# A change to a kernel

A Trainium2 kernel in raw Bass for eight cores. Each change is traced through the code before it is run; then its result is given, and at the end why.

## The inputs

From the reference program:

~~~python
kernel_name = 'mk_sandwich_d1_jaxref_1024_6cb6ac'
def setup_inputs(seed: int = 0):
    np.random.seed(seed)
    _w = jnp.asarray
    def _L0_attn_setup():
        import jax, jax.numpy as jnp
        import numpy as np
        EMB, HEADS, HIDDEN = (1024, 16, 64)
        BS, N = (2, 2048)
        key = jax.random.key(seed)
        ks = jax.random.split(key, 7)
        s_in = 1.0 / np.sqrt(EMB)
        s_u = 1.0 / np.sqrt(HEADS * HIDDEN)
        return {'x': jax.random.normal(ks[0], (BS, N, EMB), dtype=jnp.float32), 'w_q': jax.random.uniform(ks[1], (EMB, HEADS * HIDDEN), jnp.float32, -s_in, s_in), 'w_k': jax.random.uniform(ks[2], (EMB, HEADS * HIDDEN), jnp.float32, -s_in, s_in), 'w_v': jax.random.uniform(ks[3], (EMB, HEADS * HIDDEN), jnp.float32, -s_in, s_in), 'w_u': jax.random.uniform(ks[4], (HEADS * HIDDEN, EMB), jnp.float32, -s_u, s_u), 'b_u': jax.random.uniform(ks[5], (EMB,), jnp.float32, -s_u, s_u)}
    _L0_attn_in = _L0_attn_setup()
    def _L0_ffn_setup():
        import jax, jax.numpy as jnp
        import numpy as np
        from jax import lax
        T, B, I, M, O = (256, 64, 1024, 1024, 1024)
        def _xavier(key, shape):
            fan_out, fan_in = shape
            limit = float(np.sqrt(6.0 / (fan_in + fan_out)))
            return jax.random.uniform(key, shape, jnp.float32, -limit, limit)
        key = jax.random.key(seed)
        ks = jax.random.split(key, 9)
        x = jax.random.normal(ks[0], (T, B, I), jnp.float32)
        return {'x': x, 'wf': _xavier(ks[1], (M, I)), 'uf': _xavier(ks[2], (M, M)), 'bf': jnp.zeros((M,), jnp.float32), 'wi': _xavier(ks[3], (M, I)), 'ui': _xavier(ks[4], (M, M)), 'bi': jnp.zeros((M,), jnp.float32), 'wc': _xavier(ks[5], (M, I)), 'uc': _xavier(ks[6], (M, M)), 'bc': jnp.zeros((M,), jnp.float32), 'wo': _xavier(ks[7], (O, I)), 'uo': _xavier(ks[8], (O, M)), 'bo': jnp.zeros((O,), jnp.float32), 'in_c': jnp.zeros((M,), jnp.float32)}
    _L0_ffn_in = _L0_ffn_setup()
    _d = {
        "L0_attn_x": _L0_attn_in["x"],
        "L0_attn_w_q": _L0_attn_in["w_q"],
        "L0_attn_w_k": _L0_attn_in["w_k"],
        "L0_attn_w_v": _L0_attn_in["w_v"],
        "L0_attn_w_u": _L0_attn_in["w_u"],
        "L0_attn_b_u": _L0_attn_in["b_u"],
        "L0_ffn_wf": _L0_ffn_in["wf"],
        "L0_ffn_uf": _L0_ffn_in["uf"],
        "L0_ffn_bf": _L0_ffn_in["bf"],
        "L0_ffn_wi": _L0_ffn_in["wi"],
        "L0_ffn_ui": _L0_ffn_in["ui"],
        "L0_ffn_bi": _L0_ffn_in["bi"],
        "L0_ffn_wc": _L0_ffn_in["wc"],
        "L0_ffn_uc": _L0_ffn_in["uc"],
        "L0_ffn_bc": _L0_ffn_in["bc"],
        "L0_ffn_wo": _L0_ffn_in["wo"],
        "L0_ffn_uo": _L0_ffn_in["uo"],
        "L0_ffn_bo": _L0_ffn_in["bo"],
        "L0_ffn_in_c": _L0_ffn_in["in_c"],
    }
    _x0 = _d["L0_attn_x"]
    _d["L0_attn_x"] = jax.random.normal(jax.random.fold_in(jax.random.key(seed), 1), (16, 2048, 1024), dtype=_x0.dtype)
    del _x0
    return _d
~~~

## The kernel

This version passes the check below. Parts that the changes do not touch are left out, as marked.

~~~python
import numpy as np
import ml_dtypes
import concourse.bass as bass
import concourse.mybir as mybir
from concourse.bass_utils import run_bass_kernel_spmd
F32 = mybir.dt.float32
BF16 = mybir.dt.bfloat16
I32 = mybir.dt.int32
AF = mybir.ActivationFunctionType
ALU = mybir.AluOpType
NCORES = 8
SEQ = 2048
D = 1024
NB = 16
NT = 16
# ... lines 16 to 19 left out
KVS = 64 * NB
LAG = 2
NZ = 16 * NB
NEX = 3
U0 = KVS - 16
UGAP = 10
UPRE = 3
END = U0 + UGAP * UPRE + 6
NU = 2 * NT
NF = 8 * NT
NL2 = 4
FORDER = [15, 14, 13, 12] + list(range(12))
FGROUPS = [(4 * g, 4) for g in range(7)] + [(28, 2), (30, 2)]
FFN = ("wu", "wf", "wi", "wc", "uf", "ui", "uc", "uo", "wo")
def sub3(a, off, d1, d2):
    return bass.AP(a.tensor, a.offset + off, [[a.ap[0][0], a.ap[0][1]], d1, d2])
def build_program():
# ... lines 37 to 39 left out
    def din(name, shape, dt=F32):
        return nc.dram_tensor(name, shape, dt, kind="ExternalInput").ap()
# ... lines 42 to 47 stand in the diff
    wv_d = din("wv", [4, 128, 2048])
    bu_d = din("bu", [1, D])
    ffn_d = {n: din(n, [128, 8192]) for n in FFN}
    bgate_d = din("bgate", [128, 24])
    inc_d = din("in_c", [128, 8])
# ... lines 53 to 58 stand in the diff
    x1d = dint("x1d", [NT, NQ, D], F32)
    ln2 = dint("ln2", [NT, 128, 2048], BF16)
    top = [16512]
    def at(name, cols, dt, off=None, parts=128):
        size = cols * (2 if dt == BF16 else 4)
        if off is None:
            off = top[0]
            top[0] += (size + 31) // 32 * 32
        return nc.alloc_sbuf_tensor_at(name, [parts, cols], dt, offset=off, align_bytes=32).ap()
# ... lines 68 to 70 left out
    lnf = [at("lnf0", 16384, BF16)]
# ... lines 72 to 74 left out
    wb = [at(f"wb{i}", 6144, BF16) for i in range(2)]
    o_kf = here()
    kf = [at(f"kf{i}", 4096, BF16) for i in range(2)]
# ... lines 78 to 80 left out
    ex = [at(f"ex{i}", 1024, BF16) for i in range(NEX)]
    o_qb = here()
    qb = [at(f"qb{i}", 1024, BF16) for i in range(2)]
# ... lines 84 to 86 left out
    o_cuo = here()
    top[0] += 4096
    o_xs = here()
    xs = [at(f"xs{i}", 1024, F32) for i in range(4)]
    o_lnb = here()
    lnb = [at(f"lnb{i}", 1024, BF16) for i in range(4)]
    identb = at("identb", 128, BF16)
    ones1 = at("ones1", 128, BF16)
# ... lines 95 to 102 stand in the diff
    nw = [[at(f"nw{p}_{i}", 4, F32) for i in range(3)] for p in range(2)]
    ubn = [at(f"ubn{i}", 12, F32) for i in range(2)]
# ... lines 105 to 122 left out
    oft = [at(f"oft{i}", 2048, BF16, o_kf + 4096 * i) for i in range(2)]
    l2 = [at("l2_0", 2048, BF16, o_va), at("l2_1", 2048, BF16, o_va + 4096),
          at("l2_2", 2048, BF16, o_kf + 8192), at("l2_3", 2048, BF16, o_kf + 12288)]
    l2x = [at(f"l2x_{i}", 2048, BF16, o_va + 8320 + 4096 * i) for i in range(2)]
    cc = at("cc", 2048, F32, o_w + 16384)
# ... lines 128 to 133 stand in the diff
    bu_row = at("bu_row", 1024, BF16, o_lnb + 4096)
    bo_row = at("bo_row", 1024, BF16, o_lnb + 6144)
# ... lines 136 to 139 left out
    with ctx:
        E = ctx.enter_context
        def sem(name):
            return E(nc.semaphore(name))
# ... lines 144 to 164 stand in the diff
        s_k = sem("s_k")
        s_kev = sem("s_kev")
        s_v = sem("s_v")
        s_vev = sem("s_vev")
        s_s = sem("s_s")
        s_exp = sem("s_exp")
        s_msk = sem("s_msk")
        s_av = sem("s_av")
# ... lines 173 to 179 stand in the diff
        s_um = sem("s_um")
        s_lm = sem("s_lm")
        s_xsh = sem("s_xsh")
        s_x1 = sem("s_x1")
# ... lines 184 to 190 stand in the diff
        s_gg = sem("s_gg")
# ... lines 192 to 206 left out
        blk = E(nc.Block())
# ... lines 208 to 225 stand in the diff
                sp.dma_start(out=wb[u % 2], in_=wscr[u % 4]).then_inc(s_w[u % 2], 16)
            def store_nrm(a):
                b, n = divmod(a, 4)
                for blk in range(2):
                    sp.wait_ge(s_nrm, 2 * a + blk + 1)
                    sp.dma_start(out=ofd[b, 128 * blk:128 * (blk + 1), 256 * n:256 * (n + 1)],
                                 in_=nrm[a % 2][blk]).then_inc(s_nst[a % 2], 16)
            def load_ffn(name):
                sp.wait_ge(s_cf[name], 64)
                for h in range(2):
# ... lines 236 to 250 stand in the diff
                t, st = divmod(w, 2)
                sp.dma_start(out=xmt[w % 2], in_=xm[t, 128 * st:128 * (st + 1), :]
                             ).then_inc(s_xm[w % 2], 16)
            def u_stores(w):
                t, st = divmod(w, 2)
# ... lines 256 to 278 stand in the diff
                    sp.wait_ge(s_wo, 2 * (k - 7))
                sp.dma_start(out=l2f[k % 8], in_=ln2[FORDER[k]]).then_inc(s_fl[k % 8], 16)
            def load_x1(f):
                t, st = FORDER[f // 2], f % 2
                if f >= 8:
# ... lines 284 to 297 stand in the diff
                u = G // 16 + 1
                if i == 1 and 4 <= u < 64:
                    load_w(u)
                if i == 6 and u - 1 < 4:
# ... lines 302 to 316 stand in the diff
                    load_ffn("wu")
                    load_ffn("wf")
                if G == 64 * 15 + 3:
# ... lines 320 to 329 stand in the diff
                    sp.wait_ge(s_v, KVS)
                    load_ffn("uf")
                    load_ffn("ui")
# ... lines 333 to 339 stand in the diff
            for t in range(NT):
# ... lines 341 to 373 left out
        def _(gp):
            gp.memset(eps, EPS)
            gp.memset(identb, 0.0).then_inc(s_setup, 1)
            def cast_w(u):
                for k, src in enumerate((wk_d, wv_d, wq_d)):
                    gp.dma_start(out=wb[u % 2][:, 2048 * k:2048 * (k + 1)], in_=src[u]
                                 ).then_inc(s_wc[u % 2], 16)
            cast_w(0)
            gp.wait_ge(s_setup, 1)
            gp.affine_select(out=identb, in_=identb, compare_op=ALU.not_equal,
                             fill=1.0, base=0, pattern=[[-1, 128]], channel_multiplier=1
                             ).then_inc(s_setup, 1)
            gp.memset(ones1, 1.0).then_inc(s_setup, 1)
            for i in range(2):
                gp.memset(qb[i], 0.0)
            for i in range(NEX):
                ms = gp.memset(ex[i], 0.0)
            ms.then_inc(s_setup, 1)
# ... lines 392 to 418 stand in the diff
                    gp.wait_ge(s_v, 16 * (u - 1))
                    gp.wait_ge(s_wst[u % 2], 16)
                    cast_w(u)
                if i == 12 and 6 <= G // 16 < 6 + 4 * len(FFN):
                    name, h = FFN[(G // 16 - 6) // 4], (G // 16 - 6) % 4
                    gp.dma_start(out=ffnb[name][:, 2048 * h:2048 * (h + 1)],
# ... lines 425 to 437 stand in the diff
                    w = UPRE + 2 * t + (m >= 5)
                    if m in (2, 6) and w < NU:
                        apply_l2(w)
            for g, (f0, size) in enumerate(FGROUPS):
                gp.wait_ge(s_frs, g + 1)
                for k in range(size):
                    f = f0 + k
                    gp.wait_ge(s_x1r[f % 8], 16 * (f // 8 + 1))
                    gp.tensor_scalar(x1r[f % 8], x1r[f % 8], 1.0, unm[g % 2][:, k:k + 1],
                                     ALU.mult, ALU.add).then_inc(s_xn, 1)
        @blk.vector
        def _(ve):
            ndve = [0]
            def chain(inst):
                ndve[0] += 1
                inst.then_inc(s_dve, 1)
# ... lines 454 to 468 stand in the diff
                chain(ve.bn_stats(bn[:, 6:12], src[:, 512:1024]))
# ... lines 470 to 539 left out
            def normalize(a, blk):
                ve.wait_ge(s_av, 16 * a + (8 if blk == 0 else 16))
                if a >= 2:
                    ve.wait_ge(s_nst[a % 2], 32 * (a // 2))
                r = rec[a % 2][blk]
                chain(ve.reciprocal(sub3(r, 0, [1, 4], [1, 1]),
                                    sub3(PB, 512 * blk + 64, [65, 4], [1, 1])))
                chained()
                ve.tensor_tensor(sub3(nrm[a % 2][blk], 0, [64, 4], [1, 64]),
                                 sub3(PB, 512 * blk, [65, 4], [1, 64]),
                                 sub3(r, 0, [1, 4], [0, 64]), ALU.mult).then_inc(s_nrm, 1)
            def ln_all(z):
# ... lines 552 to 573 stand in the diff
                        ln_second(z)
                    if r == 2:
                        ln_mean(z)
                if G < KVS and G % 2 == 1:
                    k = G // 2
                    g4, hl = divmod(k % 8, 2)
# ... lines 580 to 607 stand in the diff
                    zero = sub3(mtab, 0, [64, 4], [1, 64])
# ... lines 609 to 612 left out
            ve.tensor_scalar(sub3(cb[0], 1792, [64, 4], [1, 64]), sub3(mtab, 0, [64, 4], [1, 64]),
                             0.0, incc[:, 7:8], ALU.mult, ALU.add).then_inc(s_c0, 1)
# ... lines 615 to 658 left out
        def _(sc):
            nact = [0]
# ... lines 661 to 670 stand in the diff
                sc.wait_ge(s_act, nact[0])
            def u_rs(w):
                p = w % 2
                sc.wait_ge(s_um, w + 1)
                small_chain(sc.activation(urs[p][:, 0:1], umv[0][:, 1:2], AF.Ln, bias=eps[:, 0:1]))
                small_chain(sc.activation(urs[p][:, 0:1], urs[p][:, 0:1], AF.Exp, scale=-0.5))
                sc.activation(unm[p][:, 0:1], negm[0], AF.Identity,
                              scale=urs[p][:, 0:1]).then_inc(s_urs, 1)
# ... lines 679 to 687 left out
            def shift_x(w):
                p = w % 2
                sc.wait_ge(s_xm[p], 16 * (w // 2 + 1))
                sc.wait_ge(s_urs, w + 1)
                sc.activation(xmt[p], xmt[p], AF.Identity,
                              bias=unm[p][:, 0:1]).then_inc(s_xsh, 1)
            def evac_q(u):
# ... lines 695 to 731 stand in the diff
                    n = 8 * t + m
# ... lines 733 to 738 stand in the diff
                    sc.activation(f, P[:, 0:256], AF.Sigmoid, bias=bgate[:, m:m + 1])
                    sc.activation(i, P[:, 256:512], AF.Sigmoid,
                                  bias=bgate[:, 8 + m:9 + m]).then_inc(s_gfa, 1)
                    sc.wait_ge(s_gg, n + 1)
# ... lines 743 to 746 left out
            for st in range(2):
                sc.wait_ge(s_cuo, st + 1)
                sc.copy(cuo[st], PT[2 + st]).then_inc(s_cuoe, 1)
            for f in range(NU):
                sc.wait_ge(s_wo, f + 1)
                if f >= 8:
                    sc.wait_ge(s_y, f - 7)
# ... lines 754 to 774 stand in the diff
                te.wait_ge(s_msk, A + 1)
                te.wait_ge(s_vev, A + 1)
                for blk in range(i // 8, 2):
                    if i == 0 and a > 0:
                        te.wait_ge(s_nrm, 2 * a - 1 + blk)
                    for hq in range(4):
                        q0 = 256 * hq + 128 * blk
                        mm = te.matmul(PB[:, 512 * blk + 65 * hq:512 * blk + 65 * (hq + 1)],
# ... lines 783 to 785 left out
                                       skip_group_check=True)
                mm.then_inc(s_av, 1)
            def k_half(G):
                u, i = divmod(G, 16)
                k, half = divmod(i, 2)
# ... lines 791 to 838 stand in the diff
                        te.wait_ge(s_vev, KVS)
# ... lines 840 to 845 stand in the diff
                                  oft[t % 2][:, 256 * dc + 128 * st:256 * dc + 128 * (st + 1)],
                                  W["wu"][:, 1024 * dc + 512 * j:1024 * dc + 512 * (j + 1)],
                                  start=(dc == 0), stop=False, skip_group_check=True)
                if dc1 == 8:
                    for j in range(2):
                        mm = te.matmul(PT[3][:, 512 * j:512 * (j + 1)], ones1[0:1, :],
                                       bu_row[0:1, 512 * j:512 * (j + 1)],
                                       start=False, stop=True, skip_group_check=True)
                    mm.then_inc(s_u, 1)
            def gate_x(n):
# ... lines 856 to 867 stand in the diff
                    te.wait_ge(s_gact, n - 2)
# ... lines 869 to 874 left out
            def gate_u(n):
                t, m = divmod(n, 8)
                P = PT[n % 3]
# ... lines 878 to 883 left out
                for gi, name in ((0, "uf"), (1, "ui"), (2, "uc")):
                    for jc in range(8):
                        mm = te.matmul(P[:, 256 * gi:256 * (gi + 1)],
                                       W[name][:, 1024 * jc + 128 * m:1024 * jc + 128 * (m + 1)],
                                       cb[t % 2][:, 256 * jc:256 * (jc + 1)],
                                       start=False, stop=(jc == 7), skip_group_check=True)
# ... lines 890 to 901 stand in the diff
                    v_tile(G)
                    if i == 13:
                        q_quad(G // 16)
                    if i == 14:
# ... lines 906 to 919 stand in the diff
            def wo_tile(f):
                k, st = divmod(f, 2)
# ... lines 922 to 971 left out
def keys_for_core(core):
    return (128 * np.arange(16)[:, None] + tile_order(core)[None, :]).reshape(-1)
# ... lines 974 to 983 left out
def by_quad(w):
    w = np.asarray(w)
    return np.ascontiguousarray(
        w.reshape(8, 128, 4, 256).transpose(2, 1, 0, 3).reshape(4, 128, 2048))
# ... lines 988 to 996 stand in the diff
        "wv": by_quad(w["L0_attn_w_v"]),
# ... lines 998 to 1019 left out
~~~

## The check

Each version is built for the chip and then run in the instruction-level simulator with its race detector on. The run must end, and the outputs must be finite and agree with the reference within bounds. A version can fail by a data race, a semaphore race, a deadlock, NaN or inf, wrong values, a read of memory that it has not written, or a refusal by the build. The simulator fills memory that was never written with NaN and refuses most reads of bytes that still belong to an earlier tile.

## Change 1, to the kernel above

~~~diff
--- before.py
+++ after.py
@@ -42,6 +42,7 @@
     def dint(name, shape, dt):
         return nc.dram_tensor(name, shape, dt, kind="Internal").ap()
     xg = din("xg", [NB, SEQ, D])
+    xt_d = din("xt", [NB, 16, 128, D])
     xm = din("xm", [NT, NQ, D])
     wq_d = din("wq", [4, 128, 2048])
     wk_d = din("wk", [4, 128, 2048])
@@ -53,6 +54,7 @@
     bo_d = din("bo", [1, D])
     masks_d = din("masks", [128, 256], BF16)
     y = nc.dram_tensor("y", [NT, NQ, D], F32, kind="ExternalOutput").ap()
+    mrd = dint("mrd", [NZ, 256], F32)
     wscr = dint("wscr", [4, 128, 6144], BF16)
     ffnb = {n: dint(n + "_b", [128, 8192], BF16) for n in FFN}
     ofd = dint("ofd", [NB, NQ, D], BF16)
@@ -95,8 +97,8 @@
     mtab = at("mtab", 256, BF16)
     bnb = [at(f"bnb{i}", 12, F32) for i in range(4)]
     mv = [at(f"mv{i}", 2, F32) for i in range(4)]
-    nm = [at(f"nm{i}", 1, F32) for i in range(4)]
-    rs = [at(f"rs{i}", 1, F32) for i in range(4)]
+    mr = [at(f"mr{i}", 2, F32) for i in range(4)]
+    bc = [at(f"bc{i}", 256, F32) for i in range(4)]
     eps = at("eps", 1, F32)
     bgate = at("bgate_sb", 24, F32)
     incc = at("incc_sb", 8, F32)
@@ -128,6 +130,8 @@
     gates = [[at(f"gt{i}_{k}", 256, F32, o_ex + 3072 * i + 1024 * k) for k in range(3)]
              for i in range(2)]
     tt = [at(f"tt{i}", 256, F32, o_qb + 1024 * i) for i in range(4)]
+    xt = [xs[3]] + [at(f"xt{i}", 1024, F32, o_lnb + 4096 * (i - 1)) for i in (1, 2)]
+    ofr = [at(f"ofr{i}", 1024, BF16, o_cuo + 2048 * i) for i in range(2)]
     xmt = xs[0:2]
     x1t = xs[2:4]
     l2b = lnb[0:2]
@@ -144,21 +148,37 @@
         PA = E(nc.psum_tensor("PA", [128, 2048], F32)).ap()
         PB = E(nc.psum_tensor("PB", [128, 2048], F32)).ap()
         PT = [PA[:, 0:1024], PA[:, 1024:2048], PB[:, 0:1024], PB[:, 1024:2048]]
-        KP = PB[:, 1024:1536]
-        VP = PB[:, 1536:1792]
+        SP2 = [PA[:, 0:512], PA[:, 512:1024]]
+        T0 = [PB[:, 512 * i:512 * (i + 1)].bitcast(BF16) for i in range(2)]
+        TO = PB[:, 1536:2048].bitcast(BF16)
+        TL = [PA[:, 1024:1536].bitcast(BF16), PB[:, 1024:1536].bitcast(BF16)]
+        KP = [PA[:, 1024:1536], PA[:, 1536:2048]]
+        VP = [PB[:, 1024:1280], PB[:, 1536:1792]]
+        def n_scores(A, pl):
+            a, i = divmod(A, 16)
+            return 24 * a + (2 * i + pl + 1 if i < 8 else 9 + i)
+        def k_bank(u, k):
+            return KP[(9 * u + (8 if k == 7 else k)) % 2]
+        def q_bank(u):
+            return KP[(9 * u + 7) % 2]
         s_setup = sem("s_setup")
         s_small = sem("s_small")
         s_brow = sem("s_brow")
         s_wst = [sem(f"s_wst{i}") for i in range(2)]
         s_wc = [sem(f"s_wc{i}") for i in range(2)]
         s_cf = {n: sem("s_cf_" + n) for n in FFN}
-        s_x = [sem(f"s_ldx{i}") for i in range(4)]
-        s_tr = [sem(f"s_tr{i}") for i in range(4)]
+        s_x = [sem(f"s_ldx{i}") for i in range(3)]
+        s_xt = [sem(f"s_ldxt{i}") for i in range(3)]
+        s_ms = [sem(f"s_ms{i}") for i in range(4)]
+        s_bc = [sem(f"s_bc{i}") for i in range(4)]
+        s_t0 = sem("s_t0")
+        s_e0 = sem("s_e0")
         s_dve = sem("s_dve")
         s_act = sem("s_act")
         s_st = sem("s_st")
         s_rs = sem("s_rs")
         s_ap = sem("s_ap")
+        s_sh = sem("s_sh")
         s_q = sem("s_q")
         s_qe = sem("s_qe")
         s_w = [sem(f"s_w{i}") for i in range(2)]
@@ -173,7 +193,9 @@
         s_nrm = sem("s_nrm")
         s_nst = [sem(f"s_nst{i}") for i in range(2)]
         s_wl = {n: sem("s_wl_" + n) for n in FFN}
-        s_of = [sem(f"s_of{i}") for i in range(2)]
+        s_ofr = [sem(f"s_ofr{i}") for i in range(2)]
+        s_tof = sem("s_tof")
+        s_oe = sem("s_oe")
         s_xm = [sem(f"s_xm{i}") for i in range(2)]
         s_u = sem("s_u")
         s_urs = sem("s_urs")
@@ -184,7 +206,8 @@
         s_lrs = sem("s_lrs")
         s_l2a = sem("s_l2a")
         s_x1st = [sem(f"s_x1st{i}") for i in range(2)]
-        s_tr2 = [sem(f"s_tr2_{i}") for i in range(2)]
+        s_t2 = sem("s_t2")
+        s_l2e = sem("s_l2e")
         s_l2st = [sem(f"s_l2st{i}") for i in range(2)]
         s_c0 = sem("s_c0")
         s_gfi = sem("s_gfi")
@@ -208,18 +231,29 @@
         @blk.sync
         def _(sp):
             def load_x(z):
-                if z >= 4:
+                if z >= 3:
+                    sp.wait_ge(s_ap if z < 19 else s_st, z - 2)
+                b, j = divmod(z, 16)
+                sp.dma_start(out=xs[z % 3], in_=xg[b, 128 * j:128 * (j + 1), :]
+                             ).then_inc(s_x[z % 3], 16)
+            def load_xt(z):
+                if z >= 19:
+                    sp.wait_ge(s_ap, z - 2)
+                elif z > 16:
+                    sp.wait_ge(s_t0, 16)
+                b, j = divmod(z, 16)
+                sp.dma_start(out=xt[(z - 16) % 3], in_=xt_d[b, j]).then_inc(s_xt[(z - 16) % 3], 16)
+            def store_stats(z):
+                sp.wait_ge(s_rs, z + 1)
+                sp.dma_start(out=bass.AP(mrd.tensor, mrd.offset + 256 * z, [[2, 128], [1, 2]]),
+                             in_=mr[z % 4]).then_inc(s_ms[z % 4], 16)
+            def load_stats(z):
+                sp.wait_ge(s_ms[z % 4], 16 * ((z - 16) // 4 + 1))
+                if z >= 20:
                     sp.wait_ge(s_ap, z - 3)
-                b, j = divmod(z, 16)
-                sp.dma_start(out=xs[z % 4], in_=xg[b, 128 * j:128 * (j + 1), :]
-                             ).then_inc(s_x[z % 4], 16)
-            def transpose_ln(z):
-                b, j = divmod(z, 16)
-                sp.wait_ge(s_ap, z + 1)
-                if b >= 2:
-                    sp.wait_ge(s_v, 64 * (b - 1))
-                sp.dma_start_transpose(out=sub3(lnf[b % 2], 128 * j, [2048, 8], [1, 128]),
-                                       in_=lnb[z % 4]).then_inc(s_tr[z % 4], 16)
+                sp.dma_start(out=bc[z % 4],
+                             in_=bass.AP(mrd.tensor, mrd.offset + 256 * z, [[0, 128], [1, 256]])
+                             ).then_inc(s_bc[z % 4], 16)
             def load_w(u):
                 sp.wait_ge(s_v, 16 * (u - 1))
                 sp.wait_ge(s_wst[u % 2], 32)
@@ -236,15 +270,14 @@
                     sp.dma_start(out=W[name][:, 4096 * h:4096 * (h + 1)],
                                  in_=ffnb[name][:, 4096 * h:4096 * (h + 1)]
                                  ).then_inc(s_wl[name], 16)
-            def load_of(t):
+            def load_ofr(w):
+                t, st = divmod(w, 2)
                 for i in range(2):
                     sp.wait_ge(s_nst[i], 64 * (t + 1))
-                if t >= 2:
-                    sp.wait_ge(s_u, 2 * (t - 1))
-                for blk in range(2):
-                    sp.dma_start_transpose(out=sub3(oft[t % 2], 128 * blk, [256, 8], [1, 128]),
-                                           in_=ofd[t, 128 * blk:128 * (blk + 1), :]
-                                           ).then_inc(s_of[t % 2], 16)
+                if w >= 2:
+                    sp.wait_ge(s_tof, w - 1)
+                sp.dma_start(out=ofr[w % 2], in_=ofd[t, 128 * st:128 * (st + 1), :]
+                             ).then_inc(s_ofr[w % 2], 16)
             def load_xm(w):
                 if w >= 2:
                     sp.wait_ge(s_x1, w - 1)
@@ -256,23 +289,11 @@
                 sp.wait_ge(s_x1, w + 1)
                 sp.dma_start(out=x1d[t, 128 * st:128 * (st + 1), :], in_=x1t[w % 2]
                              ).then_inc(s_x1st[w % 2], 16)
-                sp.wait_ge(s_l2a, w + 1)
-                if t >= NL2:
-                    sp.wait_ge(s_l2st[t % 2], 16 * (t // 2 - 1))
-                    sp.wait_ge(s_gg, 8 * (t - NL2 + 1))
-                elif t < 2:
-                    sp.wait_ge(s_av, U0)
-                else:
-                    sp.wait_ge(s_s, KVS)
-                sp.dma_start_transpose(out=sub3(l2[t % NL2], 128 * st, [256, 8], [1, 128]),
-                                       in_=l2b[w % 2]).then_inc(s_tr2[w % 2], 16)
                 if w + 2 < NU:
                     load_xm(w + 2)
-                if st == 1 and t + 2 < NT:
-                    load_of(t + 2)
+                    load_ofr(w + 2)
             def store_l2(t):
-                sp.wait_ge(s_tr2[0], 16 * (t + 1))
-                sp.wait_ge(s_tr2[1], 16 * (t + 1))
+                sp.wait_ge(s_l2e, 2 * (t + 1))
                 sp.dma_start(out=ln2[t], in_=l2[t % NL2]).then_inc(s_l2st[t % 2], 16)
             def load_final(k):
                 if k >= 8:
@@ -284,14 +305,13 @@
                     sp.wait_ge(s_yst[f % 8], 16 * (f // 8))
                 sp.dma_start(out=x1r[f % 8], in_=x1d[t, 128 * st:128 * (st + 1), :]
                              ).then_inc(s_x1r[f % 8], 16)
-            for z in range(4):
+            for z in range(3):
                 load_x(z)
             sp.dma_start(out=mtab, in_=masks_d).then_inc(s_small, 16)
             sp.dma_start(out=bgate, in_=bgate_d).then_inc(s_small, 16)
             sp.dma_start(out=incc, in_=inc_d).then_inc(s_small, 16)
-            for z in range(4):
-                transpose_ln(z)
-                load_x(z + 4)
+            for z in range(3, 6):
+                load_x(z)
             for G in range(END + 16):
                 A, i = G - 16, G % 16
                 a = A // 16
@@ -302,15 +322,28 @@
                     sp.wait_ge(s_wc[(u - 1) % 2], 48 * ((u - 1) // 2 + 1))
                     sp.dma_start(out=wscr[u - 1], in_=wb[(u - 1) % 2]
                                  ).then_inc(s_wst[(u - 1) % 2], 16)
-                if G < 16:
-                    transpose_ln(4 + G)
-                    load_x(8 + G)
+                if G < 14:
+                    load_x(6 + G)
+                if G == 10:
+                    load_xt(16)
+                if 11 <= G < 15:
+                    store_stats(5 + G)
+                if 12 <= G < 16:
+                    load_stats(4 + G)
+                if G == 14:
+                    load_xt(17)
+                    load_xt(18)
+                if G == 18:
+                    load_xt(19)
                 z = 15 + G // 4
-                if G >= 20 and G % 4 == 1:
-                    if z < NZ:
-                        transpose_ln(z)
-                    if z + 4 < NZ:
-                        load_x(z + 4)
+                if G >= 20 and z < NZ:
+                    if G % 4 == 0:
+                        store_stats(z)
+                    if G % 4 == 1:
+                        if z + 3 < NZ:
+                            load_x(z + 3)
+                        load_xt(z)
+                        load_stats(z)
                 if i == 4 and 1 <= a <= 64:
                     store_nrm(a - 1)
                 if G == 16 * 48 + 3:
@@ -320,10 +353,10 @@
                     sp.wait_ge(s_v, 64 * 15)
                     load_ffn("wi")
                     load_ffn("wc")
+                if A == U0 - 8:
+                    load_ofr(0)
+                    load_ofr(1)
                 if A == U0 + 1:
-                    sp.wait_ge(s_s, U0)
-                    load_of(0)
-                    load_of(1)
                     sp.wait_ge(s_ap, NZ)
                     load_xm(0)
                     load_xm(1)
@@ -333,7 +366,7 @@
                     load_ffn("uc")
                 if A >= U0:
                     w, r = divmod(A - U0, UGAP)
-                    if r == 4 and 1 <= w <= UPRE:
+                    if r == 5 and 1 <= w <= UPRE:
                         u_stores(w - 1)
                     if r == 8 and w >= 2 and w % 2 == 0:
                         store_l2(w // 2 - 1)
@@ -392,27 +425,43 @@
             for i in range(2):
                 ms = gp.memset(sub3(va[i], 64, [65, 64], [1, 1]), 1.0)
             ms.then_inc(s_setup, 1)
-            def apply_ln(z):
+            def apply_rows(z):
                 gp.wait_ge(s_rs, z + 1)
                 if z >= 4:
-                    gp.wait_ge(s_tr[z % 4], 16 * (z // 4))
-                gp.tensor_scalar(lnb[z % 4], xs[z % 4], nm[z % 4], rs[z % 4],
+                    gp.wait_ge(s_t0, z - 3)
+                gp.tensor_scalar(lnb[z % 4], xs[z % 3], mr[z % 4][:, 0:1], mr[z % 4][:, 1:2],
                                  ALU.add, ALU.mult).then_inc(s_ap, 1)
+            def apply_ln(z):
+                b, j = divmod(z, 16)
+                k = (z - 16) % 3
+                gp.wait_ge(s_xt[k], 16 * ((z - 16) // 3 + 1))
+                gp.wait_ge(s_bc[z % 4], 16 * ((z - 16) // 4 + 1))
+                if b >= 2:
+                    gp.wait_ge(s_v, 64 * (b - 1))
+                x3 = sub3(xt[k], 0, [128, 8], [1, 128])
+                gp.tensor_tensor(x3, x3, sub3(bc[z % 4], 0, [0, 8], [2, 128]), ALU.add
+                                 ).then_inc(s_sh, 1)
+                gp.wait_ge(s_sh, z - 15)
+                gp.tensor_tensor(sub3(lnf[b % 2], 128 * j, [2048, 8], [1, 128]), x3,
+                                 sub3(bc[z % 4], 1, [0, 8], [2, 128]), ALU.mult).then_inc(s_ap, 1)
             def apply_l2(w):
                 gp.wait_ge(s_lrs, w + 1)
                 if w >= 2:
-                    gp.wait_ge(s_tr2[w % 2], 16 * (w // 2))
+                    gp.wait_ge(s_t2, w - 1)
                 gp.tensor_scalar(l2b[w % 2], x1t[w % 2], lrs[w % 2][:, 0:1],
                                  lnmr[w % 2][:, 0:1], ALU.mult, ALU.add).then_inc(s_l2a, 1)
             for z in range(4):
-                apply_ln(z)
-            cast_w(1)
+                apply_rows(z)
             for G in range(END + 16):
                 A, i = G - 16, G % 16
-                if G < 16:
-                    apply_ln(4 + G)
-                z = 16 + G // 4
-                if G >= 16 and G % 4 == 3 and z < NZ:
+                if G < 12:
+                    apply_rows(4 + G)
+                if G == 5:
+                    cast_w(1)
+                if G in (13, 15, 17):
+                    apply_ln(16 + (G - 13) // 2)
+                z = 15 + G // 4
+                if G >= 19 and G % 4 == 3 and z < NZ:
                     apply_ln(z)
                 if G in (17, 33):
                     u = G // 16 + 1
@@ -425,13 +474,12 @@
                                  in_=ffn_d[name][:, 2048 * h:2048 * (h + 1)]
                                  ).then_inc(s_cf[name], 16)
                 if A == U0 + 1:
-                    for k in range(4):
-                        gp.wait_ge(s_tr[k], 16 * (NZ // 4))
+                    gp.wait_ge(s_ap, NZ)
                     gp.dma_start(out=bu_row[0:1, :], in_=bu_d).then_inc(s_brow, 16)
                     gp.dma_start(out=bo_row[0:1, :], in_=bo_d).then_inc(s_brow, 16)
                 if A >= U0:
                     w, r = divmod(A - U0, UGAP)
-                    if 1 <= w <= UPRE and r == 3:
+                    if 1 <= w <= UPRE and r == 4:
                         apply_l2(w - 1)
             for t in range(NT):
                 for m in range(8):
@@ -454,15 +502,19 @@
             def chained():
                 ve.wait_ge(s_dve, ndve[0])
             def ln_first(z):
-                ve.wait_ge(s_x[z % 4], 16 * (z // 4 + 1))
-                chain(ve.bn_stats(bnb[z % 4][:, 0:6], xs[z % 4][:, 0:512]))
+                ve.wait_ge(s_x[z % 3], 16 * (z // 3 + 1))
+                chain(ve.bn_stats(bnb[z % 4][:, 0:6], xs[z % 3][:, 0:512]))
             def ln_second(z):
-                chain(ve.bn_stats(bnb[z % 4][:, 6:12], xs[z % 4][:, 512:1024]))
+                chain(ve.bn_stats(bnb[z % 4][:, 6:12], xs[z % 3][:, 512:1024]))
             def ln_mean(z):
+                if 4 <= z < 20:
+                    ve.wait_ge(s_ap, z - 3)
+                elif z >= 20:
+                    ve.wait_ge(s_ms[z % 4], 16 * ((z - 16) // 4))
                 chained()
                 chain(ve.bn_aggr(mv[z % 4], bnb[z % 4]))
                 chained()
-                ve.tensor_scalar(nm[z % 4], mv[z % 4][:, 0:1], -1.0, None,
+                ve.tensor_scalar(mr[z % 4][:, 0:1], mv[z % 4][:, 0:1], -1.0, None,
                                  ALU.mult).then_inc(s_st, 1)
             def full_stats(src, bn, dst):
                 chain(ve.bn_stats(bn[:, 0:6], src[:, 0:512]))
@@ -552,22 +604,26 @@
                 ln_first(z)
                 ln_second(z)
                 ln_mean(z)
-            for z in range(4):
+            for z in range(6):
                 ln_all(z)
             for G in range(END + 16):
                 A, i = G - 16, G % 16
                 a = A // 16
                 if G == 16:
                     ve.wait_ge(s_small, 48)
+                if 0 <= a < 64 and i == LAG + 8:
+                    normalize(a, 0)
+                if 1 <= a <= 64 and i == LAG:
+                    normalize(a - 1, 1)
                 if 1 <= G <= KVS:
                     g = G - 1
                     ve.wait_ge(s_v, G)
                     ve.tensor_copy(sub3(va[(g // 16) % 2], 260 * (g % 16), [65, 4], [1, 64]),
-                                   sub3(VP, 0, [64, 4], [1, 64])).then_inc(s_vev, 1)
+                                   sub3(VP[g % 2], 0, [64, 4], [1, 64])).then_inc(s_vev, 1)
                 z, r = 16 + G // 4, G % 4
-                if G < 16:
-                    ln_all(4 + G)
-                elif z < NZ:
+                if G < 14:
+                    ln_all(6 + G)
+                elif 20 <= z < NZ:
                     if r == 0:
                         ln_first(z)
                     if r == 1:
@@ -580,28 +636,24 @@
                     ve.wait_ge(s_k, k + 1)
                     ve.tensor_copy(kf[(G // 16) % 2][:, 2048 * hl + 512 * g4:
                                                      2048 * hl + 512 * (g4 + 1)],
-                                   KP).then_inc(s_kev, 1)
+                                   k_bank(G // 16, k % 8)).then_inc(s_kev, 1)
                 if 0 <= A < KVS:
                     zc = 48 if i >= 3 else 0
                     diag = sub3(ex[A % NEX], 16 * i - zc, [256, 4], [1, 16 + zc])
-                    ve.wait_ge(s_exp, A + 1)
+                    ve.wait_ge(s_exp, n_scores(A, 1))
                     ve.tensor_tensor(diag, diag, sub3(mtab, 48 - zc, [64, 4], [1, 16 + zc]),
                                      ALU.min).then_inc(s_msk, 1)
-                if 0 <= a < 64 and i == LAG + 8:
-                    normalize(a, 0)
-                if 1 <= a <= 64 and i == LAG:
-                    normalize(a - 1, 1)
                 if A >= U0:
                     w, r = divmod(A - U0, UGAP)
-                    if w < UPRE and r == 4:
+                    if w < UPRE and r == 5:
                         u_first(w)
-                    if w < UPRE and r == 5:
+                    if w < UPRE and r == 6:
                         u_mean(w)
-                    if w < UPRE and r == 8:
+                    if w < UPRE and r == 9:
                         u_add(w)
-                    if 1 <= w <= UPRE and r == 0:
+                    if 1 <= w <= UPRE and r == 1:
                         l2_first(w - 1)
-                    if 1 <= w <= UPRE and r == 1:
+                    if 1 <= w <= UPRE and r == 2:
                         l2_mean(w - 1)
                 if U0 + 2 <= A < U0 + 10:
                     mc = A - U0 - 2
@@ -661,10 +713,36 @@
             def rstd(z):
                 nact[0] += 1
                 sc.wait_ge(s_st, z + 1)
-                sc.activation(rs[z % 4], mv[z % 4][:, 1:2], AF.Ln,
+                r = mr[z % 4][:, 1:2]
+                sc.activation(r, mv[z % 4][:, 1:2], AF.Ln,
                               bias=eps[:, 0:1]).then_inc(s_act, 1)
                 sc.wait_ge(s_act, nact[0])
-                sc.activation(rs[z % 4], rs[z % 4], AF.Exp, scale=-0.5).then_inc(s_rs, 1)
+                sc.activation(r, r, AF.Exp, scale=-0.5).then_inc(s_rs, 1)
+            def evac_t0(z):
+                sc.wait_ge(s_t0, z + 1)
+                sc.copy(sub3(lnf[0], 128 * z, [2048, 8], [1, 128]),
+                        sub3(T0[z % 2], 0, [128, 8], [1, 128])).then_inc(s_e0, 1)
+            def evac_of(w):
+                t, st = divmod(w, 2)
+                sc.wait_ge(s_tof, w + 1)
+                if t >= 2:
+                    sc.wait_ge(s_u, 2 * (t - 1))
+                else:
+                    sc.wait_ge(s_s, n_scores(U0 - 1, 1))
+                sc.copy(sub3(oft[t % 2], 128 * st, [256, 8], [1, 128]),
+                        sub3(TO, 0, [128, 8], [1, 128])).then_inc(s_oe, 1)
+            def evac_l2(w):
+                t, st = divmod(w, 2)
+                sc.wait_ge(s_t2, w + 1)
+                if t >= NL2:
+                    sc.wait_ge(s_l2st[t % 2], 16 * (t // 2 - 1))
+                    sc.wait_ge(s_gg, 8 * (t - NL2 + 1))
+                elif t < 2:
+                    sc.wait_ge(s_av, U0)
+                else:
+                    sc.wait_ge(s_s, n_scores(KVS - 1, 1))
+                sc.copy(sub3(l2[t % NL2], 128 * st, [256, 8], [1, 128]),
+                        sub3(TL[w >= UPRE], 0, [128, 8], [1, 128])).then_inc(s_l2e, 1)
             def small_chain(inst):
                 nact[0] += 1
                 inst.then_inc(s_act, 1)
@@ -695,37 +773,54 @@
                 sc.wait_ge(s_q, u + 1)
                 if u == 0:
                     sc.wait_ge(s_setup, SETUP)
-                sc.copy(qb[u % 2][0:64, 0:512], KP[0:64, :])
-                sc.copy(qb[u % 2][64:128, 512:1024], KP[64:128, :]).then_inc(s_qe, 1)
+                sc.copy(qb[u % 2][0:64, 0:512], q_bank(u)[0:64, :])
+                sc.copy(qb[u % 2][64:128, 512:1024], q_bank(u)[64:128, :]).then_inc(s_qe, 1)
             sc.wait_ge(s_setup, 1)
             for z in range(4):
                 rstd(z)
+            for z in range(4):
+                if z >= 2:
+                    rstd(z + 2)
+                evac_t0(z)
             for G in range(END + 16):
                 A, i = G - 16, G % 16
                 a = A // 16
                 if 0 <= A < KVS:
                     vs = 16 * i
-                    sc.wait_ge(s_s, A + 1)
                     if A >= NEX:
                         sc.wait_ge(s_av, A - NEX + 1)
-                    sc.activation(sub3(ex[A % NEX], vs, [256, 4], [1, 256 - vs]),
-                                  sub3(PT[A % 2], vs, [256, 4], [1, 256 - vs]),
-                                  AF.Exp, scale=1.0 / 64.0).then_inc(s_exp, 1)
-                if G < 16:
-                    rstd(4 + G)
+                    if i < 8:
+                        for pl in range(2):
+                            sc.wait_ge(s_s, n_scores(A, pl))
+                            sc.activation(sub3(ex[A % NEX], 512 * pl + vs, [256, 2], [1, 256 - vs]),
+                                          sub3(SP2[pl], vs, [256, 2], [1, 256 - vs]),
+                                          AF.Exp, scale=1.0 / 64.0).then_inc(s_exp, 1)
+                    else:
+                        sc.wait_ge(s_s, n_scores(A, 1))
+                        sc.activation(sub3(ex[A % NEX], vs, [256, 4], [1, 256 - vs]),
+                                      sub3(SP2[A % 2], vs - 128, [128, 4], [1, 256 - vs]),
+                                      AF.Exp, scale=1.0 / 64.0).then_inc(s_exp, 1)
+                if G < 14:
+                    rstd(6 + G)
+                if G < 12:
+                    evac_t0(4 + G)
                 z = 16 + G // 4
-                if G >= 16 and G % 4 == 3 and z < NZ:
+                if G >= 16 and G % 4 == 3 and 20 <= z < NZ:
                     rstd(z)
                 if G < KVS and i == 14:
                     evac_q(G // 16)
                 if A >= U0:
                     w, r = divmod(A - U0, UGAP)
-                    if w < UPRE and r == 6:
+                    if w < UPRE and r == 0:
+                        evac_of(w)
+                    if w < UPRE and r == 7:
                         u_rs(w)
-                    if w < UPRE and r == 7:
+                    if w < UPRE and r == 8:
                         shift_x(w)
-                    if 1 <= w <= UPRE and r == 2:
+                    if 1 <= w <= UPRE and r == 3:
                         l2_rs(w - 1)
+                    if 1 <= w <= UPRE and r == 5:
+                        evac_l2(w - 1)
             sc.wait_ge(s_small, 48)
             for t in range(NT):
                 for m in range(8):
@@ -733,6 +828,14 @@
                     w = UPRE + 2 * t + (m >= 5)
                     f, i, g = gates[n % 2]
                     P = PT[n % 3]
+                    if m == 0 and t > 0 and w - 1 < NU:
+                        evac_l2(w - 1)
+                    if m == 4 and w < NU:
+                        evac_l2(w)
+                    if m == 0 and w < NU:
+                        evac_of(w)
+                    if m == 4 and w + 1 < NU:
+                        evac_of(w + 1)
                     sc.wait_ge(s_gfi, n + 1)
                     if n >= 2:
                         sc.wait_ge(s_c, n - 1)
@@ -754,21 +857,27 @@
                 sc.activation(hs[f % 8], PT[f % 4], AF.Tanh).then_inc(s_h, 1)
         @blk.tensor
         def _(te):
-            def scores(A):
+            def scores(A, pl):
                 a, i = divmod(A, 16)
                 vs = 16 * i
                 if i == 0:
                     te.wait_ge(s_qe, a + 1)
                 if i % 4 == 0:
-                    te.wait_ge(s_kev, 8 * a + i // 2 + 2)
-                if A >= 2:
-                    te.wait_ge(s_exp, A - 1)
-                for pl in range(2):
-                    mm = te.matmul(sub3(PT[A % 2], 512 * pl + vs, [256, 2], [1, 256 - vs]),
-                                   kf[a % 2][:, 2048 * pl + 128 * i:2048 * pl + 128 * (i + 1)],
-                                   sub3(qb[a % 2], 256 * pl + vs, [512, 2], [1, 256 - vs]),
-                                   start=True, stop=True, skip_group_check=True)
-                mm.then_inc(s_s, 1)
+                    te.wait_ge(s_kev, 8 * a + i // 2 + pl + 1)
+                if i < 8:
+                    if A >= 1:
+                        te.wait_ge(s_exp, n_scores(A - 1 if i else A - 2 + pl, pl))
+                    out = sub3(SP2[pl], vs, [256, 2], [1, 256 - vs])
+                else:
+                    if pl == 0:
+                        te.wait_ge(s_exp, n_scores(7, i % 2) + 24 * a if i < 10
+                                   else n_scores(A - 2, 1))
+                    out = sub3(SP2[A % 2], vs - 128 + 256 * pl, [128, 2], [1, 256 - vs])
+                mm = te.matmul(out, kf[a % 2][:, 2048 * pl + 128 * i:2048 * pl + 128 * (i + 1)],
+                               sub3(qb[a % 2], 256 * pl + vs, [512, 2], [1, 256 - vs]),
+                               start=(i < 8 or pl == 0), stop=True, skip_group_check=True)
+                if i < 8 or pl == 1:
+                    mm.then_inc(s_s, 1)
             def av(A):
                 a, i = divmod(A, 16)
                 vs = 16 * i
@@ -791,48 +900,79 @@
                 g4, hl = divmod(k, 2)
                 b, n = divmod(u, 4)
                 if half == 0:
-                    if G > 0:
-                        te.wait_ge(s_kev, 8 * u + k)
-                    if i == 14:
-                        te.wait_ge(s_qe, u + 1)
+                    if k == 0 and u > 0:
+                        te.wait_ge(s_qe, u)
+                    elif k == 7:
+                        te.wait_ge(s_kev, 8 * u + 7)
+                    elif 8 * u + k >= 2:
+                        te.wait_ge(s_kev, 8 * u + k - 1)
                     if i == 0:
                         if u < 4:
                             te.wait_ge(s_wc[u % 2], 48 * (u // 2 + 1))
                         else:
                             te.wait_ge(s_w[u % 2], 16 * (u // 2 - 1))
                     if n == 0 and hl == 0:
-                        for j in range(4 * g4, 4 * g4 + 4):
-                            te.wait_ge(s_tr[j % 4], 16 * (4 * b + g4 + 1))
+                        te.wait_ge(s_ap if b else s_e0, 16 * b + 4 * g4 + 4)
                 for dmc in range(4 * half, 4 * half + 4):
-                    mm = te.matmul(KP, wb[u % 2][:, 256 * dmc + 128 * hl:256 * dmc + 128 * (hl + 1)],
+                    mm = te.matmul(k_bank(u, k), wb[u % 2][:, 256 * dmc + 128 * hl:256 * dmc + 128 * (hl + 1)],
                                    lnf[b % 2][:, 2048 * dmc + 512 * g4:2048 * dmc + 512 * (g4 + 1)],
                                    start=(dmc == 0), stop=(dmc == 7), skip_group_check=True)
                 if half == 1:
                     mm.then_inc(s_k, 1)
             def q_quad(u):
                 b = u // 4
-                te.wait_ge(s_kev, 8 * u + 7)
+                te.wait_ge(s_kev, 8 * u + 6)
                 for pl in range(2):
                     for dmc in range(8):
                         col = 4096 + 256 * dmc + 128 * pl
-                        mm = te.matmul(KP[:, 256 * pl:256 * (pl + 1)], wb[u % 2][:, col:col + 128],
+                        mm = te.matmul(q_bank(u)[:, 256 * pl:256 * (pl + 1)], wb[u % 2][:, col:col + 128],
                                        sub3(lnf[b % 2], 2048 * dmc, [128, 16], [1, 16]),
                                        start=(dmc == 0), stop=(dmc == 7), skip_group_check=True)
                 mm.then_inc(s_q, 1)
             def v_tile(G):
                 u, i = divmod(G, 16)
                 b = u // 4
-                if G > 0:
-                    te.wait_ge(s_vev, G)
+                if G > 1:
+                    te.wait_ge(s_vev, G - 1)
                 for dmc in range(8):
-                    mm = te.matmul(VP, lnf[b % 2][:, 2048 * dmc + 128 * i:2048 * dmc + 128 * (i + 1)],
+                    mm = te.matmul(VP[G % 2], lnf[b % 2][:, 2048 * dmc + 128 * i:2048 * dmc + 128 * (i + 1)],
                                    wb[u % 2][:, 2048 + 256 * dmc:2048 + 256 * (dmc + 1)],
                                    start=(dmc == 0), stop=(dmc == 7), skip_group_check=True)
                 mm.then_inc(s_v, 1)
+            def transpose_x(z):
+                te.wait_ge(s_ap, z + 1)
+                if z == 0:
+                    te.wait_ge(s_setup, 2)
+                if z >= 2:
+                    te.wait_ge(s_e0, z - 1)
+                for c in range(8):
+                    mm = te.transpose(T0[z % 2][:, 128 * c:128 * (c + 1)],
+                                      lnb[z % 4][:, 128 * c:128 * (c + 1)], identb)
+                mm.then_inc(s_t0, 1)
+            def transpose_of(w):
+                te.wait_ge(s_ofr[w % 2], 16 * (w // 2 + 1))
+                if w == 0:
+                    te.wait_ge(s_vev, KVS)
+                else:
+                    te.wait_ge(s_x1, w)
+                for c in range(8):
+                    mm = te.transpose(TO[:, 128 * c:128 * (c + 1)],
+                                      ofr[w % 2][:, 128 * c:128 * (c + 1)], identb)
+                mm.then_inc(s_tof, 1)
+            def transpose_l2(w):
+                te.wait_ge(s_l2a, w + 1)
+                if w < UPRE:
+                    te.wait_ge(s_kev, KVS // 2)
+                    if w > 0:
+                        te.wait_ge(s_l2e, w)
+                for c in range(8):
+                    mm = te.transpose(TL[w >= UPRE][:, 128 * c:128 * (c + 1)],
+                                      l2b[w % 2][:, 128 * c:128 * (c + 1)], identb)
+                mm.then_inc(s_t2, 1)
             def u_part(w, dc0, dc1):
                 t, st = divmod(w, 2)
                 if dc0 == 0:
-                    te.wait_ge(s_of[t % 2], 32 * (t // 2 + 1))
+                    te.wait_ge(s_oe, w + 1)
                     if w == 0:
                         te.wait_ge(s_wl["wu"], 32)
                         te.wait_ge(s_brow, 32)
@@ -840,6 +980,8 @@
                         te.wait_ge(s_kev, KVS // 2)
                     else:
                         te.wait_ge(s_x1, w)
+                    if w > UPRE:
+                        te.wait_ge(s_l2e, w)
                 for dc in range(dc0, dc1):
                     for j in range(2):
                         te.matmul(PT[3][:, 512 * j:512 * (j + 1)],
@@ -856,12 +998,13 @@
                 t, m = divmod(n, 8)
                 P = PT[n % 3]
                 if m == 0:
-                    te.wait_ge(s_tr2[0], 16 * (t + 1))
-                    te.wait_ge(s_tr2[1], 16 * (t + 1))
+                    te.wait_ge(s_l2e, 2 * (t + 1))
                 if n == 0:
                     for name in ("wf", "wi", "wc"):
                         te.wait_ge(s_wl[name], 32)
-                    te.wait_ge(s_exp, KVS)
+                    te.wait_ge(s_exp, n_scores(KVS - 1, 1))
+                if n == 1:
+                    te.wait_ge(s_l2e, UPRE)
                 if n == 2:
                     te.wait_ge(s_nrm, 128)
                 if n >= 3:
@@ -890,12 +1033,18 @@
                     if gi == 1:
                         mm.then_inc(s_gfi, 1)
                 mm.then_inc(s_gg, 1)
+            for z in range(4):
+                transpose_x(z)
             for G in range(END + 16):
                 A, i = G - 16, G % 16
                 if 0 <= A < KVS:
-                    scores(A)
+                    scores(A, 0)
                 if G < KVS and i != 14:
                     k_half(G)
+                if G < 12:
+                    transpose_x(4 + G)
+                if 0 <= A < KVS:
+                    scores(A, 1)
                 if LAG <= A < KVS + LAG:
                     av(A - LAG)
                 if G < KVS:
@@ -906,14 +1055,26 @@
                         k_half(G)
                 if A >= U0:
                     w, r = divmod(A - U0, UGAP)
-                    if r < 4 and w < UPRE:
-                        u_part(w, 2 * r, 2 * r + 2)
+                    if r == 0 and w < UPRE:
+                        transpose_of(w)
+                    if 1 <= r < 5 and w < UPRE:
+                        u_part(w, 2 * r - 2, 2 * r)
+                    if r == 5 and 1 <= w <= UPRE:
+                        transpose_l2(w - 1)
             gate_x(0)
             for n in range(NF):
                 t, m = divmod(n, 8)
                 w = UPRE + 2 * t + (m >= 5)
                 if n + 1 < NF:
                     gate_x(n + 1)
+                if m == 0 and t > 0 and w - 1 < NU:
+                    transpose_l2(w - 1)
+                if m == 4 and w < NU:
+                    transpose_l2(w)
+                if m == 0 and w < NU:
+                    transpose_of(w)
+                if m == 4 and w + 1 < NU:
+                    transpose_of(w + 1)
                 if m in (1, 5) and w < NU:
                     u_part(w, 0, 8)
                 gate_u(n)
@@ -988,9 +1149,12 @@
 _CACHE = {}
 def fused_in_map(x, w, c):
     rows = rows_for_core(c)
+    xg = np.ascontiguousarray(x[:, keys_for_core(c), :])
     cols = [np.asarray(w["L0_ffn_" + n]).reshape(8, 128).T for n in ("bf", "bi", "bc")]
     m = {
-        "xg": np.ascontiguousarray(x[:, keys_for_core(c), :]),
+        "xg": xg,
+        "xt": np.ascontiguousarray(xg.reshape(NB, 16, 128, 8, 128).transpose(0, 1, 4, 3, 2)
+                                   ).reshape(NB, 16, 128, D),
         "xm": np.ascontiguousarray(x[:, rows, :]),
         "wq": by_quad(w["L0_attn_w_q"]),
         "wk": by_quad(w["L0_attn_w_k"]),
~~~

### Trace

1. Hunks in order.
 - Inputs: `xt_d` is a host-transposed copy of x; `mrd` is a DRAM scratch for mean and rstd pairs.
 - SBUF: `nm`, `rs` become `mr` (4 × 2 F32) and `bc` (4 × 256 F32). `xt[0]` is `xs[3]`, `xt[1..2]` lie over `lnb`, and `ofr` lies at `o_cuo`.
 - PSUM: `SP2` is PA banks 0 and 1, `KP` PA banks 2 and 3, `T0` PB banks 0 and 1, `VP` PB banks 2 and 3. `TL` is PA bank 2 or PB bank 2; `TO` is PB bank 3.
 - Semaphores: `s_x` shrinks to three. New are `s_xt`, `s_ms`, `s_bc`, `s_t0`, `s_e0`, `s_sh`, `s_ofr`, `s_tof`, `s_oe`, `s_t2`, `s_l2e`.
 - sync: DMA transposes go; `load_x` has three slots; `load_xt`, `store_stats`, `load_stats`, `load_ofr` come in.
 - gpsimd: `apply_rows` for z < 16, and an in-place `apply_ln` for z ≥ 16.
 - vector: `ln_all` covers 0..5, then 6..19, then the spread form from 20. `normalize` moves up; U steps shift by one.
 - scalar: evacuations `evac_t0`, `evac_of`, `evac_l2`; exp is split by plane.
 - tensor: scores by plane, PE transposes, double-buffered K and V banks.

2. `T0` and `PB` accumulation share banks. `av(0)` first runs at G = 18. Do all evacuations of `T0` precede it? `te.wait_ge(s_ap if b else s_e0, 16 * b + 4 * g4 + 4)` with g4 = 3 at G = 12 asks `s_e0` ≥ 16, and TensorE's matmuls start in program order, so `av(0)` is behind that wait.

3. Transposes write bf16 into bitcast banks: 8 × 128 bf16 = 2048 bytes, exactly one bank. The Trainium skill's PSUM page says transposes write the input dtype, and in aligned pairs for unit step and even length, which holds here.

4. Scores for i ≥ 8 put both planes in one bank: four blocks at stride 128, width 256 − vs ≤ 128. Does plane 1 with `start=False` add to stale data? Plane 0's `start=True` clears the bank's written bits, and plane 1 has other columns, so it overwrites. The wait at i = 8 is `n_scores(7, 0) + 24a` = 24a + 15, which is plane 0 of tile 7 in bank 0; i = 9 gives 24a + 16, plane 1 in bank 1. Both match the banks.

5. The removed `sp.wait_ge(s_l2a, w + 1)` in `u_stores` used to delay `load_xm(w + 2)`, and so the rewriting of `x1t[w % 2]`. Is that rewrite still ordered after `apply_l2(w)`? TensorE's `transpose_l2(w)` waits `s_l2a` ≥ w + 1 and stands in the block w + 1, ahead of `u_part(w + 2)`, whose `s_u` precedes the add. The order survives, given an add that reads that product; the body of `u_add` is left out.

6. Startup. `load_x` 0..2 are free; z = 3 waits `s_ap` ≥ 1. Vector runs `ln_all` 0..5, and for z = 4 waits `s_ap` ≥ 1, which `apply_rows(0)` gives after `rstd(0)`. Scalar then goes `evac_t0(0)`, `evac_t0(1)`, `rstd(4)`, `evac_t0(2)`, `rstd(5)`, `evac_t0(3)`. TensorE's `transpose_x(2)` needs `s_e0` ≥ 1. No cycle appears.

7. G = 0: sync `load_x(6)` waits `s_ap` ≥ 4, met by the four `apply_rows`. Vector `ln_all(6)` waits `s_x[0]` ≥ 48 (z = 0, 3, 6) and `s_ap` ≥ 3. G = 13: `load_x(19)` waits `s_st` ≥ 17; vector runs `ln_all(19)`, slot 1, 16·7 = 112 from z = 1, 4, 7, 10, 13, 16, 19. The counts agree so far.

8. `xt` overlays `lnb`: `load_xt(17)` and `load_xt(18)` wait `s_t0` ≥ 16, so every transpose of `lnb` is done; `load_xt(16)` goes to `xs[3]`, which the three-slot `xs` no longer uses. The statistics go out after `s_rs` ≥ z + 1 and come back after the full 16 on `s_ms`. In order.

9. Next is the handover from z = 19 to z = 20. Vector's branch is `elif 20 <= z < NZ` with `z = 16 + G // 4`, so at G = 16 it calls `ln_first(20)`. That runs `ve.wait_ge(s_x[z % 3], 16 * (z // 3 + 1))`: slot 2, value 16·7 = 112. Which loads feed slot 2?

10. Sync's calls of `load_x`, all printed: `range(3)` gives 0..2; `range(3, 6)` gives 3..5; `if G < 14: load_x(6 + G)` gives 6..19; then under `G >= 20` with `z = 15 + G // 4`, `G % 4 == 1`, `load_x(z + 3)`. The first such trip is G = 21, z = 20, which loads 23. Nothing loads 20, 21 or 22. The old code loaded `8 + G` for G < 16, up to 23, and resumed at 24; the new first stretch stops at 19 but resumes at 23.

11. Slot 2 has then received z = 2, 5, 8, 11, 14, 17: six loads, 96. Vector waits for 112. Could z = 23 (also slot 2) supply the seventh, making this only wrong data? Sync reaches G = 20 first and runs `store_stats(20)`, which waits `s_rs` ≥ 21, that is `rstd(20)`, which waits `s_st` ≥ 21, that is `ln_mean(20)`, which vector issues after the stuck `ln_first(20)`. Even past that, `load_x(23)` waits `s_st` ≥ 21. The cycle is closed: vector waits on sync, sync on scalar, scalar on vector.

12. Can another engine break it? Only `load_x` increments `s_x`, and it runs only on sync, an in-order stream. Vector is stuck in G = 16 after its `s_vev` copy of tile 15; TensorE soon stops on `s_vev` or `s_msk`. No other place raises these counts.

13. Remaining places, briefly. The order of transposes in the main loop is l2: 3 at t = 0, m = 4, then 4 at t = 1, m = 0; of: 3, 4, 5; `u_part` waits `s_oe` ≥ w + 1 and, for w > 3, `s_l2e` ≥ w, so PB banks 2 and 3 are free. `gate_x(1)` waits `s_l2e` ≥ 3 for `TL[0]`. `bc` adds 4 KiB per partition; a total cannot be formed, since allocations are left out.

14. Weighing: startup up to G = 15 shows no unordered access, and the missing loads of z = 20, 21, 22 leave vector waiting for 112 with 96 delivered, on every schedule. A refusal for space is a lesser possibility. The forecast is a hang early in the attention phase.

Verdict before the run: it deadlocks (chance of passing: 3 in 100).

### Result

The version deadlocked.

~~~text
DeadlockException: Deadlock detected!
simulate(): machine quiescent with 5 timeline(s) still parked — deadlock:
  Core 0: SP waits for ACT, ACT waits for PE, PE waits for DVE, DVE waits for SP.
  Core 0: SP is stuck at I-238 (EventSemaphore, just before kernel.py:248): s_rs (Sem135) is 20 and must be >= 21. ACT I-16037 (Activation, kernel.py:720) would add 1, but comes 8 instructions after I-16029, where ACT is stuck; 235 more instructions would add to it.
  Core 0: ACT is stuck at I-16029 (EventSemaphore, just before kernel.py:795): s_av (Sem149) is 0 and must be >= 1. PE I-22902 (Matmult, kernel.py:891) would add 1, but comes 9 instructions after I-22893, where PE is stuck; 1023 more instructions would add to it.
  Core 0: PE is stuck at I-22893 (EventSemaphore, just before kernel.py:891): s_msk (Sem148) is 0 and must be >= 1. DVE I-5184 (TensorTensor, kernel.py:644) would add 1, but comes 3 instructions after I-5181, where DVE is stuck; 1023 more instructions would add to it.
  Core 0: DVE is stuck at I-5181 (EventSemaphore, just before kernel.py:506): s_ldx2 (Sem118) is 96 and must be >= 112. SP I-241 (DMACopy, kernel.py:237) would add 16, but comes 3 instructions after I-238, where SP is stuck; 77 more instructions would add to it.
  Core 0: PL is stuck at I-3359 (EventSemaphore, just before kernel.py:442): s_ldxt1 (Sem120) is 16 and must be >= 32. SP I-243 (DMACopy, kernel.py:245) would add 16, but comes 5 instructions after I-238, where SP is stuck; 78 more instructions would add to it.
~~~

## Trying a fix

Steps 9 to 11 found this fault: DVE waits at `s_ldx2` for 112 with 96 there, because `load_x` stops at 19 and resumes at 23. The next `load_x` stands behind SP's wait for `s_rs` >= 21. A repair must issue loads 20, 21 and 22 before `store_stats(20)`.

~~~diff
--- before.py
+++ after.py
@@ -323,5 +323,5 @@
                     sp.dma_start(out=wscr[u - 1], in_=wb[(u - 1) % 2]
                                  ).then_inc(s_wst[(u - 1) % 2], 16)
-                if G < 14:
+                if G < 17:
                     load_x(6 + G)
                 if G == 10:
~~~

The first stretch now reaches z = 22 at G = 16, and G = 21 goes on with 23, so slot 2 gets its seventh load. The new waits are `s_st` >= 18, 19 and 20, all raised by `ln_all` of z up to 19, and they also guard the slots' earlier readers. No space changes. The main risk is a second fault in attention or in the later transposes, which the hang hid; printed counts there appear consistent. Chance of passing: 77 in 100.

The patched version passed the check.

The passing run confirms the cure in the simulator; the patched version was not run on a chip. The patch adds the missing loads, with the waits for slot reuse, and gives up no part of the change. The cause asks too much with "must issue loads 20, 21 and 22 before `store_stats(20)`": only load 20 has to precede it. Loads 21 and 22 could follow it, ahead of `store_stats(21)` and `store_stats(22)`.

## Why change 1 failed

The rule comes from the code: each load that a wait counts must stand, in sync's order, ahead of any wait of sync's that depends on that count. Before the change, the first stretch and the steady loop met without a gap. A chip would hang too, since the hang page of the Trainium skill names unsatisfiable semaphore waits as a cause.

The trace in hindsight. The forecast was right. Step 10 decided it by listing every `load_x` call, and step 11 by placing the next load of the slot behind a wait that depends on it; both hold. The message shows the ring through TensorE, which step 12 foresaw with `s_msk`.

Step 5 rested on the unprinted body of `u_add`, and step 13 could not total the space. The program was built and simulated, so the refusal doubt of step 14 is settled; the patched version's run covers the later phases in the simulator only.

To carry over. When a change alters the slot count or prefetch distance of a buffer loaded by a prologue, a first stretch and a steady loop, list the indices that each part loads and check that the last of one and the first of the next leave no gap.
